# A change to a kernel

A Trainium2 kernel in raw Bass. Each change is traced through the code before it is run; then its result is given, and at the end why.

## The inputs

From the reference program:

~~~python
kernel_name = 'mk_flamingo_gated_d1_seqx_r8_191c3a'
~~~

The reference program's inputs, by name, type and shape:

~~~text
x: float32 [64, 128, 128]
ctx_1024: float32 [64, 77, 128]
g_xattn: float32 [1]
g_ffn: float32 [1]
L0_xattn_wq: float32 [128, 128]
L0_xattn_wk: float32 [128, 128]
L0_xattn_wv: float32 [128, 128]
L0_ffn_Wr: float32 [128, 8]
L0_ffn_br: float32 [8]
L0_ffn_W1: float32 [8, 128, 256]
L0_ffn_b1: float32 [8, 256]
L0_ffn_W2: float32 [8, 256, 128]
L0_ffn_b2: float32 [8, 128]
~~~

## The kernel

This version passes the check below. Parts that the changes do not touch are left out, as marked.

~~~python
from contextlib import ExitStack
import concourse.bass as bass
from concourse import mybir
ALU = mybir.AluOpType
ACT = mybir.ActivationFunctionType
AXIS_X = mybir.AxisListType.X
F32 = mybir.dt.float32
BF16 = mybir.dt.bfloat16
U32 = mybir.dt.uint32
EPS = 1e-5
HEAD_ROWS = 32
ATT_LAG = 2
GROUP_LAG = 6
EXPERT_LAG = 7
def upper(ap):
    return ap.bitcast(BF16).rearrange("p (n t) -> p n t", t=2)[:, :, 1]
def due(count):
    return not isinstance(count, int) or count > 0
def flamingo_kernel(nc, x, ctx_t, g_xattn, g_ffn, wq_t, wkv_t, w_router, b_router, w1, b1, w2, b2, out):
    B, S, D = x.shape
    GROUPS, _, KEYS4 = ctx_t.shape
    NB = B // GROUPS
    KEYS = KEYS4 // NB
    KEYS_E = KEYS + KEYS % 2
    HEADS, DEPTH = 16, D // 16
    PER = 128 // HEAD_ROWS
    HG = HEADS // PER
    E = w_router.shape[1]
    HID = w1.shape[1] // E
    HC = HID // 128
    TOK = NB * S
    VW = 2 * DEPTH + 1
    SCALE = 1.0 / float(DEPTH) ** 0.5
    assert S == 128 and D == 128 and PER * HG == HEADS and E == 2 * NB
    SLOTS = B + EXPERT_LAG + 1
    BODY = 2 * NB
    FIRST = EXPERT_LAG + NB + 1
    LAST = B - NB
    assert (LAST - FIRST) % BODY == 0
    with ExitStack() as stack:
        def sb(name, shape, dt=F32):
            return stack.enter_context(nc.sbuf_tensor(name, shape, dt))
        def sem(name):
            return stack.enter_context(nc.semaphore(name))
# ... lines 45 to 75 left out
        xT1 = sb("xT1", [128, S])
        q_rows = [sb(f"q_rows{i}", [128, HEADS, HEAD_ROWS], BF16) for i in range(2)]
        k_rows = sb("k_rows", [KEYS_E, HEADS, HEAD_ROWS], BF16)
        v_cols = [sb(f"v_cols{i}", [KEYS, HEADS, VW], BF16) for i in range(4)]
        qT = [sb(f"qT{i}", [128, HG, S], BF16) for i in range(2)]
        qmT = sb("qmT", [128, HG, S], BF16)
        kT = [sb(f"kT{i}", [128, HG, PER, KEYS], BF16) for i in range(2)]
        neg_max = sb("neg_max", [128, HEADS])
        probs = [sb(f"probs{i}", [KEYS, PER * S]) for i in range(HG)]
        probs_lo = [sb(f"probs_lo{i}", [KEYS, PER * S], BF16) for i in range(HG)]
        o_sum = sb("o_sum", [128, HEADS, DEPTH])
        o_rden = sb("o_rden", [128, HEADS])
        o_norm = sb("o_norm", [128, HEADS, DEPTH])
        x1 = [sb(f"x1_{i}", [128, NB, D]) for i in range(2)]
        stats2 = sb("stats2", [128, 6])
# ... lines 91 to 118 left out
        def bank(name):
            return stack.enter_context(nc.psum_tensor(name, [128, 512], F32))
# ... lines 121 to 126 left out
        W_LOADS = 12
# ... lines 128 to 145 left out
        s_kTd, s_kTa = sem("kT_made_by_dve"), sem("kT_made_by_act")
        s_max = sem("max_made")
        s_mhi, s_mlo = sem("max_hi_made"), sem("max_lo_made")
        s_plo = sem("probs_lo_made")
        s_osum, s_orden, s_onorm, s_x1 = sem("o_sum_made"), sem("o_rden_made"), sem("o_norm_made"), sem("x1_made")
# ... lines 151 to 166 left out
        p_xT1, p_q, p_kv, p_qT, p_kT = (sem("pe_" + n) for n in ("xT1", "q", "kv", "qT", "kT"))
        p_max, p_qmT, p_st, p_pv = (sem("pe_" + n) for n in ("max_scores", "qmT", "scores", "values"))
        p_f1, p_f2 = sem("pe_hidden"), sem("pe_expert")
        p_xT2, p_rt = sem("pe_xT2"), sem("pe_router")
        ROUTE = 7
        FILLS = 13
        def kt_view(rows):
            return bank_b[:].bitcast(BF16)[rows, 0:HG * 80].rearrange("p (h k) -> p h k", h=HG)[:, :, 0:KEYS]
        def slots(eng, slot):
            for s in range(FIRST):
                slot(s, s, 0)
            with eng.Fori(0, (LAST - FIRST) // BODY) as it:
                for n in range(FIRST, FIRST + BODY):
                    slot(it * BODY + n, n, it)
            for s in range(LAST, SLOTS):
                slot(s, s, 0)
        def active(s, lag):
            return not isinstance(s, int) or 0 <= s - lag < B
        def group_of(n, it, lag):
            return it * (BODY // NB) + (n - lag) // NB
        def group_at(s, n, it, lag):
            if (n - lag) % NB != 0 or not active(s, lag):
                return None
            return group_of(n, it, lag)
        block = stack.enter_context(nc.Block())
        @block.sync
# ... lines 193 to 196 left out
            def load(g, par):
                if due(NB * (g - 1)):
                    sp.wait_ge(s_x1, NB * (g - 1))
                sp.dma_start(x_in[par][:], x_g[g]).then_inc(s_x[par], 16)
                if due(NB * (g - 1)):
                    sp.wait_ge(p_kv, NB * (g - 1))
                sp.dma_start(ctx_in[par][:], ctx_g[g]).then_inc(s_ctx[par], 16)
            def store(g):
                sp.wait_ge(s_acc, E * (g + 1))
                sp.dma_start(out_g[g], result[:]).then_inc(s_out, 16)
# ... lines 207 to 232 left out
        def _(pe):
            mm = nc.tensor.matmul
            def x1_transpose(b, n):
                if due(b):
                    pe.wait_ge(s_qT, b)
                pe.wait_ge(s_xn1, b + 1)
                nc.tensor.transpose(bank_a[:, 0:S], xn1[n % 2][:], ident[:]).then_inc(p_xT1, 1)
            def project_q(b):
                pe.wait_ge(s_xT1, b + 1)
                mm(bank_a[:, 0:D], xT1[:], wq_sb[:], start=True, stop=True).then_inc(p_q, 1)
            def project_kv(b, n, it):
                if due(16 * (it + n // BODY + 1)):
                    pe.wait_ge(s_ctx[(n // NB) % 2], 16 * (it + n // BODY + 1))
                if due(b - 1):
                    pe.wait_ge(s_qmT, b - 1)
                if isinstance(b, int) and b >= 1:
                    if due(b):
                        pe.wait_ge(s_kTd, b)
                    if due(b):
                        pe.wait_ge(s_kTa, b)
                mm(bank_b[0:KEYS, 0:2 * D], ctx_in[(n // NB) % 2][:, n % NB, :], wkv_sb[:],
                   start=True, stop=True).then_inc(p_kv, 1)
            def transpose_q(b, n, it):
                pe.wait_ge(s_qlo, b + 1)
                if due(b - 1):
                    pe.wait_ge(s_mclr, b - 1)
                g = group_at(b, n, it, GROUP_LAG)
                if g is not None:
                    pe.wait_ge(s_xT2, g + 1)
                view = bank_a[:].bitcast(BF16)
                for h in range(HG):
                    last = nc.tensor.transpose(view[:, h * S:(h + 1) * S],
                                               q_rows[n % 2][:, h * PER:(h + 1) * PER, :], ident_b[:])
                last.then_inc(p_qT, 1)
            def transpose_k(b, n, it):
                pe.wait_ge(s_klo, b + 1)
                pe.wait_ge(s_vlo, b + 1)
                g = group_at(b, n, it, EXPERT_LAG)
                if g is not None:
                    pe.wait_ge(s_logit0, g + 1)
                view = bank_b[:].bitcast(BF16)
                for h in range(HG):
                    last = nc.tensor.transpose(view[:, h * 80:h * 80 + KEYS_E],
                                               k_rows[:, h * PER:(h + 1) * PER, :],
                                               ident_b[0:KEYS_E, 0:KEYS_E])
                last.then_inc(p_kT, 1)
            def max_scores(b, n, h):
                pe.wait_ge(s_qT, b + 1)
                pe.wait_ge(s_kTd, b + 1)
                pe.wait_ge(s_kTa, b + 1)
                if h < 2:
                    if due(HG * (b - 1) + 3 + h):
                        pe.wait_ge(s_exp, HG * (b - 1) + 3 + h)
                else:
                    if due(HG * b + h - 1):
                        pe.wait_ge(s_max, HG * b + h - 1)
                mm(score_bank[h % 2][:, 0:PER * KEYS], qT[n % 2][:, h, :],
                   kT[n % 2][:, h, :, :], start=True, stop=True).then_inc(p_max, 1)
            def transpose_qm(b, n):
                pe.wait_ge(s_mlo, b + 1)
                made = min(b + 2, B) if isinstance(b, int) else b + 2
                pe.wait_ge(s_kTd, made)
                pe.wait_ge(s_kTa, made)
                view = bank_b[:].bitcast(BF16)
                for h in range(HG):
                    last = nc.tensor.transpose(view[:, h * S:(h + 1) * S],
                                               q_rows[n % 2][:, h * PER:(h + 1) * PER, :], ident_b[:])
                last.then_inc(p_qmT, 1)
            def scores(b, n, h):
                pe.wait_ge(s_qmT, b + 1)
                if h < 2:
                    pe.wait_ge(s_max, HG * b + h + 3)
                else:
                    if due(HG * b + h - 1):
                        pe.wait_ge(s_exp, HG * b + h - 1)
                for j in range(PER):
                    last = mm(score_bank[h % 2][0:KEYS, j * S:(j + 1) * S], kT[n % 2][:, h, j, :],
                              qmT[:, h, :], start=(j == 0), stop=True, skip_group_check=True)
                last.then_inc(p_st, 1)
            def values(b, n, h):
                if h == 0:
                    if due(b):
                        pe.wait_ge(s_osum, b)
                    if due(b):
                        pe.wait_ge(s_orden, b)
                pe.wait_ge(s_plo, HG * b + h + 1)
                hi = upper(probs[h][:])
                for j in range(PER):
                    head = h * PER + j
                    o = o_bank[:, head * VW:(head + 1) * VW]
                    v = v_cols[n % 4][:, head, :]
                    mm(o, hi[:, j * S:(j + 1) * S], v, start=(head == 0), stop=False,
                       skip_group_check=True)
                    last = mm(o, probs_lo[h][:, j * S:(j + 1) * S], v, start=False, stop=True,
                              skip_group_check=True)
                last.then_inc(p_pv, 1)
            def x2_transpose(g, s):
                pe.wait_ge(s_xn2, g + 1)
                if isinstance(s, int) and s >= B:
                    pass
                else:
                    pe.wait_ge(s_qlo, s + 1)
                if isinstance(s, int) and s >= B:
                    pe.wait_ge(s_qT, B)
                for i in range(NB):
                    last = nc.tensor.transpose(bank_a[:, i * S:(i + 1) * S], xn2[:, i, :], ident[:])
                last.then_inc(p_xT2, 1)
            def route(g, s, par):
                pe.wait_ge(s_xlo, g + 1)
                pe.wait_ge(s_xmid, g + 1)
                pe.wait_ge(s_wr, 6)
                if isinstance(s, int) and s >= B:
                    pe.wait_ge(s_qmT, B)
                    pe.wait_ge(s_kTd, B)
                    pe.wait_ge(s_kTa, B)
                else:
                    pe.wait_ge(s_klo, s + 1)
                    pe.wait_ge(s_vlo, s + 1)
                hi = upper(xT2[par][:])
                for i in range(NB):
                    cut = slice(i * S, (i + 1) * S)
                    o = bank_b[:, i * 3 * E:(i + 1) * 3 * E]
                    mm(o, hi[:, cut], wr3[:], start=(i == 0), stop=False, skip_group_check=True)
                    mm(o, xT2_mid[par][:, cut], wr3[:], start=False, stop=False, skip_group_check=True)
                    last = mm(o, xT2_lo[:, cut], wr3[:], start=False, stop=True, skip_group_check=True)
                last.then_inc(p_rt, 1)
            def hidden_part(t, m, par, g):
                if m == 0:
                    pe.wait_ge(s_xT2, g + 1)
                    if isinstance(g, int) and g == 0:
                        pe.wait_ge(s_wlo, 2)
                if due(t - 1):
                    pe.wait_ge(s_relu, t - 1)
                cut = slice(m * 128, (m + 1) * 128)
                o = hidden_bank[m % 2][:]
                w_hi = upper(w1_sb[:])
                mm(o, w_hi[:, cut], upper(xT2[par][:]), start=True, stop=False)
                mm(o, w1_lo[:, cut], upper(xT2[par][:]), start=False, stop=False)
                if m == 0:
                    pe.wait_ge(s_xmid, g + 1)
                mm(o, w_hi[:, cut], xT2_mid[par][:], start=False, stop=True).then_inc(p_f1, 1)
            def expert_out(e, m, tokens):
                if tokens[0] == 0:
                    if due(e):
                        pe.wait_ge(s_gated, e)
                    pe.wait_ge(s_hlo, HC * (e + 1))
                    if isinstance(e, int) and e == 0:
                        pe.wait_ge(s_b2, 5)
                    bias = b2_split[:, None, m * D:(m + 1) * D].to_broadcast([96, NB, D])
                    mm(y_bank[:], ones_b[:], bias, start=True, stop=False, skip_group_check=True)
                w_hi = upper(w2_sb[:])
                for i in tokens:
                    cut = slice(i * S, (i + 1) * S)
                    for c in range(HC):
                        k = (HC * m + c) % 4
                        w = slice((HC * m + c) * D, (HC * m + c + 1) * D)
                        hi = upper(hidden[k][:])
                        mm(y_bank[:, cut], hi[:, cut], w_hi[:, w], start=False, stop=False,
                           skip_group_check=True)
                        mm(y_bank[:, cut], hi[:, cut], w2_lo[:, w], start=False, stop=False,
                           skip_group_check=True)
                        last = mm(y_bank[:, cut], hidden_lo[k][:, cut], w_hi[:, w], start=False,
                                  stop=(c == HC - 1), skip_group_check=True)
                if tokens[-1] == NB - 1:
                    last.then_inc(p_f2, 1)
            def slot(s, n, it):
                a, b, c = active(s, 0), active(s, 1), active(s, ATT_LAG)
                f = active(s, EXPERT_LAG)
                u = s - EXPERT_LAG
                m0 = 2 * ((n - EXPERT_LAG) % NB)
                par = ((n - EXPERT_LAG) // NB) % 2
                prev = not isinstance(s, int) or 1 <= u <= B
                g2 = group_at(s, n, it, GROUP_LAG)
                gr = group_at(s, n, it, EXPERT_LAG)
                def h_part(k):
                    if f:
                        hidden_part(4 * u + k, 2 * m0 + k, par, group_of(n, it, EXPERT_LAG))
                def y_part(which, tokens):
                    if (prev if which < 0 else f):
                        expert_out(2 * u + which, (m0 + which) % E, tokens)
                if a:
                    x1_transpose(s, n)
                h_part(0)
                if c:
                    transpose_qm(s - 2, n)
                h_part(1)
                if c:
                    scores(s - 2, n, 0)
                    scores(s - 2, n, 1)
                if a:
                    project_q(s)
                y_part(-1, [0, 1])
                if c:
                    scores(s - 2, n, 2)
                if a:
                    project_kv(s, n, it)
                y_part(-1, [2, 3])
                if c:
                    scores(s - 2, n, 3)
                    values(s - 2, n - 2, 0)
                h_part(2)
                if g2 is not None:
                    x2_transpose(g2, s)
                if c:
                    values(s - 2, n - 2, 1)
                if b:
                    max_scores(s - 1, n - 1, 0)
                h_part(3)
                if c:
                    values(s - 2, n - 2, 2)
                if b:
                    max_scores(s - 1, n - 1, 1)
                if gr is not None:
                    route(gr, s, par)
                if a:
                    transpose_q(s, n, it)
                y_part(0, [0, 1])
                if c:
                    values(s - 2, n - 2, 3)
                if b:
                    max_scores(s - 1, n - 1, 2)
                if a:
                    transpose_k(s, n, it)
                y_part(0, [2, 3])
                if b:
                    max_scores(s - 1, n - 1, 3)
            pe.wait_ge(s_w, 16 * W_LOADS)
            pe.wait_ge(s_ident, 2)
            pe.wait_ge(s_fill, FILLS)
            slots(pe, slot)
        @block.scalar
        def _(act):
            copy = nc.scalar.copy
            def exp_scores(b, n, h):
                act.wait_ge(p_st, HG * b + h + 1)
                if due(HG * (b - 1) + h + 1):
                    act.wait_ge(p_pv, HG * (b - 1) + h + 1)
                nc.scalar.activation(probs[h][:], score_bank[h % 2][0:KEYS, 0:PER * S], ACT.Exp,
                                     scale=SCALE).then_inc(s_exp, 1)
            def relu(u, m0, k):
                t, e, m = 4 * u + k, 2 * u + k // HC, m0 + k
                act.wait_ge(p_f1, t + 1)
                if due(e - 1):
                    act.wait_ge(p_f2, e - 1)
                nc.scalar.activation(hidden[m % 4][:], hidden_bank[m % 2][:], ACT.Relu,
                                     bias=b1_sb[:, m:m + 1]).then_inc(s_relu, 1)
            def slot(s, n, it):
                a, c = active(s, 0), active(s, ATT_LAG)
                f = active(s, EXPERT_LAG)
                u = s - EXPERT_LAG
                m0 = 4 * ((n - EXPERT_LAG) % NB)
                g2 = group_at(s, n, it, GROUP_LAG)
                gr = group_at(s, n, it, EXPERT_LAG)
                if a:
                    act.wait_ge(p_xT1, s + 1)
                    if due(s):
                        act.wait_ge(p_q, s)
                    copy(xT1[:], bank_a[:, 0:S]).then_inc(s_xT1, 1)
                if f:
                    relu(u, m0, 0)
                if c:
                    if due(s - 1):
                        act.wait_ge(p_qmT, s - 1)
                    if due(HG * (s - 2)):
                        act.wait_ge(p_st, HG * (s - 2))
                    copy(qmT[:].rearrange("p h s -> p (h s)"),
                         bank_b[:].bitcast(BF16)[:, 0:HG * S]).then_inc(s_qmT, 1)
                if f:
                    relu(u, m0, 1)
                if c:
                    exp_scores(s - 2, n, 0)
                    exp_scores(s - 2, n, 1)
                if a:
                    act.wait_ge(p_q, s + 1)
                    if due(s - 1):
                        act.wait_ge(p_qmT, s - 1)
                    q = bank_a[:, 0:D].rearrange("p (h d) -> p h d", h=HEADS)
                    copy(q_rows[n % 2][:, :, 0:2 * DEPTH].rearrange("p h (t d) -> p h t d", t=2),
                         q.unsqueeze(2).to_broadcast([128, HEADS, 2, DEPTH])).then_inc(s_qhi, 1)
                if c:
                    exp_scores(s - 2, n, 2)
                if a:
                    act.wait_ge(p_kv, s + 1)
                    if due(s):
                        act.wait_ge(p_kT, s)
                    k = bank_b[0:KEYS, 0:D].rearrange("p (h d) -> p h d", h=HEADS)
                    k_out = k_rows[0:KEYS, :, 0:4 * DEPTH].rearrange("p h (t d) -> p h t d", t=4)
                    copy(k_out[:, :, 0:4:2, :][:, :, 0:2, :],
                         k.unsqueeze(2).to_broadcast([KEYS, HEADS, 2, DEPTH])).then_inc(s_khi, 1)
                    if due(HG * (s - 3)):
                        act.wait_ge(p_pv, HG * (s - 3))
                    v = bank_b[0:KEYS, D:2 * D].rearrange("p (h d) -> p h d", h=HEADS)
                    copy(v_cols[n % 4][:, :, 0:DEPTH], v).then_inc(s_vhi, 1)
                if c:
                    exp_scores(s - 2, n, 3)
                if f:
                    relu(u, m0, 2)
                if g2 is not None:
                    par = ((n - GROUP_LAG) // NB) % 2
                    act.wait_ge(p_xT2, g2 + 1)
                    if due(E * HC * (g2 - 1)):
                        act.wait_ge(p_f1, E * HC * (g2 - 1))
                    copy(xT2[par][:], bank_a[:]).then_inc(s_xT2, 1)
                if f:
                    relu(u, m0, 3)
                if a:
                    act.wait_ge(p_qT, s + 1)
                    if due(HG * (s - 1)):
                        act.wait_ge(p_max, HG * (s - 1))
                    copy(qT[n % 2][:].rearrange("p h s -> p (h s)"),
                         bank_a[:].bitcast(BF16)[:, 0:HG * S]).then_inc(s_qT, 1)
                if g2 is not None:
                    act.wait_ge(s_xrest, g2 + 1)
                    copy(xT2_mid[par][:], xT2_rest[:]).then_inc(s_xmid, 1)
                if gr is not None:
                    act.wait_ge(s_route, ROUTE * gr + 3)
                    nc.scalar.activation(gap_exp[:], top_gap[:], ACT.Exp).then_inc(s_gexp, 1)
                if a:
# ... lines 551 to 562 left out
        def _(dve):
            V = nc.vector
            def norm1_stats(g, par, loads):
                dve.wait_ge(s_x[par], 16 * loads)
                if due(g):
                    dve.wait_ge(s_mv1, g)
                for i in range(NB):
                    last = V.bn_stats(stats1[:, i, :], x_in[par][:, i, :])
                last.then_inc(s_st1, 1)
            def norm1_mean(g, par):
                for i in range(NB):
                    last = V.bn_aggr(mv1[par][:, i, :], stats1[:, i, :])
                last.then_inc(s_mv1, 1)
                dve.wait_ge(s_mv1, g + 1)
                if due(g):
                    dve.wait_ge(s_rstd1, g)
                V.tensor_scalar_add(ve1[:], mv1[par][:, :, 1], EPS).then_inc(s_ve1, 1)
            def norm1(b, n, g):
                i, par = n % NB, (n // NB) % 2
                dve.wait_ge(s_rstd1, g + 1)
                if due(b - 1):
                    dve.wait_ge(p_xT1, b - 1)
                V.tensor_scalar(xn1[n % 2][:], x_in[par][:, i, :], mv1[par][:, i, 0:1],
                                rstd1[par][:, i:i + 1], ALU.subtract, ALU.mult).then_inc(s_xn1, 1)
            def probs_low(b, h):
                dve.wait_ge(s_exp, HG * b + h + 1)
                if due(HG * (b - 1) + h + 1):
                    dve.wait_ge(p_pv, HG * (b - 1) + h + 1)
                V.tensor_tensor(probs_lo[h][:], probs[h][:], upper(probs[h][:]),
                                ALU.subtract).then_inc(s_plo, 1)
            def head_max(b, h):
                dve.wait_ge(p_max, HG * b + h + 1)
                if h == 0:
                    if due(b):
                        dve.wait_ge(s_mlo, b)
                V.tensor_reduce(neg_max[:, h * PER:(h + 1) * PER],
                                score_bank[h % 2][:, 0:PER * KEYS].rearrange("p (j k) -> p j k", j=PER),
                                AXIS_X, ALU.max, negate=True).then_inc(s_max, 1)
            def gate_expert(e, m, par, g):
                dve.wait_ge(p_f2, e + 1)
                if due(e - m % 2):
                    dve.wait_ge(s_acc, e - m % 2)
                if m == 0:
                    dve.wait_ge(s_gates, g + 1)
                V.tensor_tensor(gated[m % 2][:], y_bank[:].rearrange("p (i d) -> p i d", i=NB),
                                gates[par][:, :, m:m + 1].to_broadcast([128, NB, D]),
                                ALU.mult).then_inc(s_gated, 1)
            def route(g, par):
                r0 = ROUTE * g
                dve.wait_ge(p_rt, g + 1)
                if due(r0):
                    dve.wait_ge(s_route, r0)
                V.tensor_reduce(logits0[:], bank_b[:, 0:NB * 3 * E].rearrange(
                    "p (i t e) -> p i e t", i=NB, t=3), AXIS_X, ALU.add).then_inc(s_logit0, 1)
                dve.wait_ge(s_logit0, g + 1)
                if due(g):
                    dve.wait_ge(s_gates, g)
                V.tensor_tensor(logits[:], logits0[:], br_sb[:, None, :].to_broadcast([128, NB, E]),
                                ALU.add).then_inc(s_route, 1)
            def route_top(g):
                r0 = ROUTE * g
                for i in range(NB):
                    last = V.max(top8[:, i, :], logits[:, i, :])
                last.then_inc(s_route, 1)
                dve.wait_ge(s_route, r0 + 2)
                if due(g):
                    dve.wait_ge(s_gexp, g)
                V.tensor_tensor(top_gap[:], top8[:, :, 1], top8[:, :, 0],
                                ALU.subtract).then_inc(s_route, 1)
                for i in range(NB):
                    last = V.max_index(top8_at[:, i, :], top8[:, i, :], logits[:, i, :])
                last.then_inc(s_route, 1)
                dve.wait_ge(s_route, r0 + 4)
                V.tensor_tensor(first[:], expert_no[:], top8_at[:, :, 0:1].to_broadcast([128, NB, E]),
                                ALU.is_equal)
                V.tensor_tensor(second[:], expert_no[:], top8_at[:, :, 1:2].to_broadcast([128, NB, E]),
                                ALU.is_equal).then_inc(s_route, 1)
            def route_gates(g, par):
                r0 = ROUTE * g
                dve.wait_ge(s_gexp, g + 1)
                V.tensor_scalar_add(gap_one[:], gap_exp[:], 1.0).then_inc(s_route, 1)
                dve.wait_ge(s_route, r0 + 6)
                V.reciprocal(gap_inv[:], gap_one[:]).then_inc(s_route, 1)
                dve.wait_ge(s_route, r0 + 7)
                dve.wait_ge(s_tanh, 1)
                V.tensor_scalar(gate1[:], gap_inv[:], tanh_g[:, 1:2], None, ALU.mult).then_inc(s_gate, 1)
                dve.wait_ge(s_gate, 4 * g + 1)
                V.tensor_tensor(gate2[:], gate1[:], gap_exp[:], ALU.mult).then_inc(s_gate, 1)
                V.tensor_tensor(first_g[:], first[:], gate1[:].unsqueeze(2).to_broadcast([128, NB, E]),
                                ALU.mult).then_inc(s_gate, 1)
                dve.wait_ge(s_gate, 4 * g + 2)
                V.tensor_tensor(second_g[:], second[:], gate2[:].unsqueeze(2).to_broadcast([128, NB, E]),
                                ALU.mult).then_inc(s_gate, 1)
                dve.wait_ge(s_gate, 4 * g + 4)
                if due(E * (g - 1)):
                    dve.wait_ge(s_gated, E * (g - 1))
                V.tensor_tensor(gates[par][:], first_g[:], second_g[:], ALU.add).then_inc(s_gates, 1)
            def slot(s, n, it):
                a, b, c = active(s, 0), active(s, 1), active(s, ATT_LAG)
                u = s - EXPERT_LAG
                m0 = 2 * ((n - EXPERT_LAG) % NB)
                par = ((n - EXPERT_LAG) // NB) % 2
                loop = not isinstance(s, int)
                g2 = group_at(s, n, it, GROUP_LAG)
                gr = group_at(s, n, it, EXPERT_LAG)
                cb, cn = s - 2, n - 2
                c_par = (cn // NB) % 2
                if loop or 1 <= u <= B:
                    gate_expert(2 * u - 2, (m0 - 2) % E, ((n - 1 - EXPERT_LAG) // NB) % 2,
                                group_of(n, it, EXPERT_LAG + 1))
                if g2 is not None:
                    dve.wait_ge(s_mv2, NB * (g2 + 1))
                    if due(g2):
                        dve.wait_ge(s_rstd2, g2)
                    p2 = ((n - GROUP_LAG) // NB) % 2
                    V.tensor_scalar_add(ve2[:], mv2[p2][:, :, 1], EPS).then_inc(s_ve2, 1)
                if (loop or 0 <= s + 1 < B):
                    norm1(s + 1, n + 1, group_of(n, it, -1))
                if c:
                    probs_low(cb, 0)
                    probs_low(cb, 1)
                if a:
                    dve.wait_ge(s_qhi, s + 1)
                    V.tensor_tensor(q_rows[n % 2][:, :, 2 * DEPTH:3 * DEPTH],
                                    bank_a[:, 0:D].rearrange("p (h d) -> p h d", h=HEADS),
                                    q_rows[n % 2][:, :, 0:DEPTH], ALU.subtract).then_inc(s_qlo, 1)
                if g2 is not None:
                    dve.wait_ge(s_rstd2, g2 + 1)
                    if due(g2):
                        dve.wait_ge(p_xT2, g2)
                    for i in range(NB):
                        last = V.tensor_scalar(xn2[:, i, :], x1[p2][:, i, :], mv2[p2][:, i, 0:1],
                                               rstd2[:, i:i + 1], ALU.subtract, ALU.mult)
                    last.then_inc(s_xn2, 1)
                if loop or 1 <= u <= B:
                    gate_expert(2 * u - 1, (m0 - 1) % E, ((n - 1 - EXPERT_LAG) // NB) % 2,
                                group_of(n, it, EXPERT_LAG + 1))
                if c:
                    probs_low(cb, 2)
                if a:
                    dve.wait_ge(s_khi, s + 1)
                    dve.wait_ge(s_vhi, s + 1)
                    V.tensor_tensor(k_rows[0:KEYS, :, DEPTH:2 * DEPTH],
                                    bank_b[0:KEYS, 0:D].rearrange("p (h d) -> p h d", h=HEADS),
                                    k_rows[0:KEYS, :, 0:DEPTH], ALU.subtract).then_inc(s_klo, 1)
                    V.tensor_tensor(v_cols[n % 4][:, :, DEPTH:2 * DEPTH],
                                    bank_b[0:KEYS, D:2 * D].rearrange("p (h d) -> p h d", h=HEADS),
                                    v_cols[n % 4][:, :, 0:DEPTH], ALU.subtract).then_inc(s_vlo, 1)
                if c:
                    probs_low(cb, 3)
                if gr is not None:
                    route(gr, par)
                if g2 is not None:
                    dve.wait_ge(s_xT2, g2 + 1)
                    if due(g2):
                        dve.wait_ge(s_xmid, g2)
                    if due(g2):
                        dve.wait_ge(s_xlo, g2)
                    V.tensor_tensor(xT2_rest[:], xT2[p2][:], upper(xT2[p2][:]),
                                    ALU.subtract).then_inc(s_xrest, 1)
                if gr is not None:
                    dve.wait_ge(s_route, ROUTE * gr + 1)
                if b:
                    head_max(s - 1, 0)
                if gr is not None:
                    route_top(gr)
                if b:
                    head_max(s - 1, 1)
                if c:
                    dve.wait_ge(p_pv, HG * (cb + 1))
                    if due(cb):
                        dve.wait_ge(s_onorm, cb)
                    o = o_bank[:, 0:HEADS * VW].rearrange("p (h v) -> p h v", h=HEADS)
                    V.tensor_reduce(o_sum[:], o[:, :, 0:2 * DEPTH].rearrange("p h (t d) -> p h d t", t=2),
                                    AXIS_X, ALU.add).then_inc(s_osum, 1)
                    V.reciprocal(o_rden[:], o[:, :, 2 * DEPTH]).then_inc(s_orden, 1)
                if b:
                    head_max(s - 1, 2)
                if c:
                    dve.wait_ge(s_osum, cb + 1)
                    dve.wait_ge(s_orden, cb + 1)
                    if due(cb):
                        dve.wait_ge(s_x1, cb)
                    V.tensor_tensor(o_norm[:], o_sum[:], o_rden[:].unsqueeze(2).to_broadcast(
                        [128, HEADS, DEPTH]), ALU.mult).then_inc(s_onorm, 1)
                if b:
                    head_max(s - 1, 3)
                if c:
                    dve.wait_ge(s_onorm, cb + 1)
                    dve.wait_ge(s_tanh, 1)
                    if cn % NB == 0:
                        if due(E * group_of(n, it, ATT_LAG) - 2 * E + 1):
                            dve.wait_ge(s_acc, E * group_of(n, it, ATT_LAG) - 2 * E + 1)
                    V.scalar_tensor_tensor(out=x1[c_par][:, cn % NB, :],
                                           in0=o_norm[:].rearrange("p h d -> p (h d)"),
                                           scalar=tanh_g[:, 0:1], in1=x_in[c_par][:, cn % NB, :],
                                           op0=ALU.mult, op1=ALU.add).then_inc(s_x1, 1)
                if b:
                    bb, q = s - 1, q_rows[(n - 1) % 2]
                    dve.wait_ge(s_max, HG * (bb + 1))
                    V.tensor_copy(q[:, :, 3 * DEPTH], neg_max[:]).then_inc(s_mhi, 1)
                    dve.wait_ge(s_mhi, bb + 1)
                    V.tensor_tensor(q[:, :, 3 * DEPTH + 1], neg_max[:], q[:, :, 3 * DEPTH],
                                    ALU.subtract).then_inc(s_mlo, 1)
                if c:
                    dve.wait_ge(s_x1, cb + 1)
                    if due(cb):
                        dve.wait_ge(s_mv2, cb)
                    V.bn_stats(stats2[:], x1[c_par][:, cn % NB, :]).then_inc(s_st2, 1)
                norm_next = n % NB == 1 and (loop or s < B - NB)
                if norm_next:
                    norm1_stats(group_of(n, it, 0) + 1, (n // NB + 1) % 2, it + (n // NB + 1) // 2 + 1)
                if gr is not None:
                    route_gates(gr, par)
                if c:
                    dve.wait_ge(s_st2, cb + 1)
                if norm_next:
                    if due(group_of(n, it, 0) + 2):
                        dve.wait_ge(s_st1, group_of(n, it, 0) + 2)
                    if due(NB * group_of(n, it, 0)):
                        dve.wait_ge(s_xn1, NB * group_of(n, it, 0))
                if a:
                    dve.wait_ge(p_kT, s + 1)
                    if due(HG * (s - 1)):
                        dve.wait_ge(p_st, HG * (s - 1))
                    for j in range(PER // 2, PER):
                        r = slice(HEAD_ROWS * j, HEAD_ROWS * (j + 1))
                        last = V.tensor_copy(kT[n % 2][r, :, j, :], kt_view(r))
                    last.then_inc(s_kTd, 1)
                if c:
                    V.bn_aggr(mv2[c_par][:, cn % NB, :], stats2[:]).then_inc(s_mv2, 1)
                if norm_next:
                    norm1_mean(group_of(n, it, 0) + 1, (n // NB + 1) % 2)
            dve.wait_ge(s_w, 16 * W_LOADS)
            norm1_stats(0, 0, 1)
            dve.wait_ge(s_st1, 1)
            norm1_mean(0, 0)
            V.tensor_tensor(wr_rest[:], wr_sb[:], upper(wr_sb[:]), ALU.subtract).then_inc(s_wr, 1)
            V.tensor_copy(wr3[:, 0, :], upper(wr_sb[:])).then_inc(s_wr, 1)
            dve.wait_ge(s_wr, 2)
            V.tensor_tensor(wr_rest2[:], wr_rest[:], upper(wr_rest[:]), ALU.subtract).then_inc(s_wr, 1)
            V.tensor_copy(wr3[:, 1, :], upper(wr_rest[:])).then_inc(s_wr, 1)
            dve.wait_ge(s_wr, 4)
            V.tensor_copy(wr3[:, 2, :], wr_rest2[:]).then_inc(s_wr, 2)
            dve.wait_ge(s_fill, FILLS)
            norm1(0, 0, 0)
            slots(dve, slot)
        @block.gpsimd
        def _(pool):
            G = nc.gpsimd
            def hidden_low(u, m0, k):
                t, e, m = 4 * u + k, 2 * u + k // HC, 2 * m0 + k
                pool.wait_ge(s_relu, t + 1)
                if due(e - 1):
                    pool.wait_ge(p_f2, e - 1)
                G.tensor_tensor(hidden_lo[m % 4][:], hidden[m % 4][:], upper(hidden[m % 4][:]),
                                ALU.subtract).then_inc(s_hlo, 1)
            def add_expert(e, m, par, g):
                pool.wait_ge(s_gated, e + 1)
                if due(e):
                    pool.wait_ge(s_acc, e)
                if m == 0:
                    src = x1[par]
                    pool.wait_ge(s_x1, NB * (g + 1))
                else:
                    src = acc
                if m == E - 1:
                    if due(16 * g):
                        pool.wait_ge(s_out, 16 * g)
                    dst = result
                else:
                    dst = acc
                G.tensor_tensor(dst[:], gated[m % 2][:], src[:], ALU.add).then_inc(s_acc, 1)
            def slot(s, n, it):
                f = active(s, EXPERT_LAG)
                u = s - EXPERT_LAG
                m0 = 2 * ((n - EXPERT_LAG) % NB)
                loop = not isinstance(s, int)
                g2 = group_at(s, n, it, GROUP_LAG)
                prev = loop or 1 <= u <= B
                p_par = ((n - 1 - EXPERT_LAG) // NB) % 2
                p_g = group_of(n, it, EXPERT_LAG + 1)
                if g2 is not None:
                    pool.wait_ge(s_ve2, g2 + 1)
                    if due(g2):
                        pool.wait_ge(s_xn2, g2)
                    G.tensor_tensor(rstd2[:], ve2[:], power[:], ALU.pow).then_inc(s_rstd2, 1)
                if prev:
                    add_expert(2 * u - 2, (m0 - 2) % E, p_par, p_g)
                if f:
                    hidden_low(u, m0, 0)
                if active(s, ATT_LAG):
                    if due(s - 1):
                        pool.wait_ge(p_qmT, s - 1)
                if f:
                    hidden_low(u, m0, 1)
                if active(s, ATT_LAG):
                    G.memset(q_rows[n % 2][:, :, 3 * DEPTH:3 * DEPTH + 2], 0.0).then_inc(s_mclr, 1)
                if prev:
                    add_expert(2 * u - 1, (m0 - 1) % E, p_par, p_g)
                if f:
                    hidden_low(u, m0, 2)
                    hidden_low(u, m0, 3)
                if g2 is not None:
                    pool.wait_ge(s_xmid, g2 + 1)
                    if due(g2):
                        pool.wait_ge(p_rt, g2)
                    G.tensor_tensor(xT2_lo[:], xT2_rest[:], xT2_mid[((n - GROUP_LAG) // NB) % 2][:],
                                    ALU.subtract).then_inc(s_xlo, 1)
                if n % NB == 1 and (loop or s < B - NB):
                    rstd_of_norm1(group_of(n, it, 0) + 1, (n // NB + 1) % 2)
            def rstd_of_norm1(g, par):
                pool.wait_ge(s_ve1, g + 1)
                if due(NB * (g - 1)):
                    pool.wait_ge(s_xn1, NB * (g - 1))
                G.tensor_tensor(rstd1[par][:], ve1[:], power[:], ALU.pow).then_inc(s_rstd1, 1)
            G.memset(b2_rows[:], 0.0).then_inc(s_zero, 1)
            G.memset(ident[:], 0.0).then_inc(s_ident0, 1)
            G.memset(ident_b[:], 0.0).then_inc(s_ident0, 1)
            G.memset(power[:], -0.5).then_inc(s_fill, 1)
            pool.wait_ge(s_ident0, 2)
            for t in (ident, ident_b):
                G.affine_select(out=t[:], in_=t[:], compare_op=ALU.not_equal, fill=1.0, base=0,
                                pattern=[[-1, 128]], channel_multiplier=1).then_inc(s_ident, 1)
            for t in (*q_rows, *kT):
                G.memset(t[:], 0.0).then_inc(s_fill, 1)
            G.memset(k_rows[:], 0.0).then_inc(s_zero, 1)
            for t in v_cols:
                G.memset(t[:, :, 2 * DEPTH:VW], 1.0).then_inc(s_fill, 1)
            G.memset(ones_b[:], 1.0).then_inc(s_fill, 1)
            G.iota(expert_no[:], pattern=[[0, NB], [1, E]], base=0, channel_multiplier=0,
                   allow_small_or_imprecise_dtypes=True).then_inc(s_fill, 1)
            G.memset(b2_split[:], 0.0).then_inc(s_fill, 1)
            pool.wait_ge(s_zero, 2)
            G.memset(k_rows[:, :, 3 * DEPTH:3 * DEPTH + 2], 1.0).then_inc(s_fill, 1)
            pool.wait_ge(s_fill, FILLS)
            rstd_of_norm1(0, 0)
            pool.wait_ge(s_w, 16 * W_LOADS)
            G.tensor_tensor(w1_lo[:], w1_sb[:], upper(w1_sb[:]), ALU.subtract).then_inc(s_wlo, 1)
            G.tensor_tensor(w2_lo[:], w2_sb[:], upper(w2_sb[:]), ALU.subtract).then_inc(s_wlo, 1)
            G.tensor_tensor(b2_rest[:], b2_rows[:], upper(b2_rows[:]), ALU.subtract).then_inc(s_b2, 1)
            pool.wait_ge(s_b2, 1)
            G.tensor_tensor(b2_rest2[:], b2_rest[:], upper(b2_rest[:]), ALU.subtract).then_inc(s_b2, 1)
            pool.wait_ge(s_b2, 2)
            pool.wait_ge(s_b2, 2)
            G.tensor_copy(b2_split[0:1, :], upper(b2_rows[0:1, :])).then_inc(s_b2, 1)
            G.tensor_copy(b2_split[32:33, :], upper(b2_rest[32:33, :])).then_inc(s_b2, 1)
            G.tensor_copy(b2_split[64:65, :], b2_rest2[64:65, :]).then_inc(s_b2, 1)
            pool.wait_ge(s_b2, 5)
            slots(pool, slot)
def kernel(x, ctx_1024, g_xattn, g_ffn, L0_xattn_wq, L0_xattn_wk, L0_xattn_wv, L0_ffn_Wr, L0_ffn_br,
           L0_ffn_W1, L0_ffn_b1, L0_ffn_W2, L0_ffn_b2):
    import numpy as np
    import concourse.bacc as bacc
    from concourse.bass_utils import run_bass_kernel_spmd
    x = np.asarray(x)
    ctx = np.asarray(ctx_1024)
    B, K, D = ctx.shape
    E, _, H = np.asarray(L0_ffn_W1).shape
# ... lines 922 to 936 left out
    aps = [nc.dram_tensor(k, v.shape, mybir.dt.from_np(v.dtype), kind="ExternalInput").ap()
           for k, v in arrays.items()]
    out = nc.dram_tensor("out", x.shape, F32, kind="ExternalOutput").ap()
# ... lines 940 to 943 left out
~~~

## The check

Each version is built for the chip and then run in the instruction-level simulator with its race detector on. The run must end, and the outputs must be finite and agree with the reference within bounds. A version can fail by a data race, a semaphore race, a deadlock, NaN or inf, wrong values, a read of memory that it has not written, or a refusal by the build. The simulator fills memory that was never written with NaN and refuses most reads of bytes that still belong to an earlier tile.

## Change 1, to the kernel above

~~~diff
--- before.py
+++ after.py
@@ -410,9 +410,9 @@
                 def y_part(which, tokens):
                     if (prev if which < 0 else f):
                         expert_out(2 * u + which, (m0 + which) % E, tokens)
+                h_part(0)
                 if a:
                     x1_transpose(s, n)
-                h_part(0)
                 if c:
                     transpose_qm(s - 2, n)
                 h_part(1)
@@ -430,18 +430,20 @@
                 if c:
                     scores(s - 2, n, 3)
                     values(s - 2, n - 2, 0)
+                if b:
+                    max_scores(s - 1, n - 1, 0)
                 h_part(2)
                 if g2 is not None:
                     x2_transpose(g2, s)
                 if c:
                     values(s - 2, n - 2, 1)
                 if b:
-                    max_scores(s - 1, n - 1, 0)
+                    max_scores(s - 1, n - 1, 1)
                 h_part(3)
                 if c:
                     values(s - 2, n - 2, 2)
                 if b:
-                    max_scores(s - 1, n - 1, 1)
+                    max_scores(s - 1, n - 1, 2)
                 if gr is not None:
                     route(gr, s, par)
                 if a:
@@ -450,12 +452,10 @@
                 if c:
                     values(s - 2, n - 2, 3)
                 if b:
-                    max_scores(s - 1, n - 1, 2)
+                    max_scores(s - 1, n - 1, 3)
                 if a:
                     transpose_k(s, n, it)
                 y_part(0, [2, 3])
-                if b:
-                    max_scores(s - 1, n - 1, 3)
             pe.wait_ge(s_w, 16 * W_LOADS)
             pe.wait_ge(s_ident, 2)
             pe.wait_ge(s_fill, FILLS)
@@ -483,13 +483,13 @@
                 m0 = 4 * ((n - EXPERT_LAG) % NB)
                 g2 = group_at(s, n, it, GROUP_LAG)
                 gr = group_at(s, n, it, EXPERT_LAG)
+                if f:
+                    relu(u, m0, 0)
                 if a:
                     act.wait_ge(p_xT1, s + 1)
                     if due(s):
                         act.wait_ge(p_q, s)
                     copy(xT1[:], bank_a[:, 0:S]).then_inc(s_xT1, 1)
-                if f:
-                    relu(u, m0, 0)
                 if c:
                     if due(s - 1):
                         act.wait_ge(p_qmT, s - 1)
@@ -676,8 +676,6 @@
                         dve.wait_ge(s_rstd2, g2)
                     p2 = ((n - GROUP_LAG) // NB) % 2
                     V.tensor_scalar_add(ve2[:], mv2[p2][:, :, 1], EPS).then_inc(s_ve2, 1)
-                if (loop or 0 <= s + 1 < B):
-                    norm1(s + 1, n + 1, group_of(n, it, -1))
                 if c:
                     probs_low(cb, 0)
                     probs_low(cb, 1)
@@ -710,6 +708,8 @@
                                     v_cols[n % 4][:, :, 0:DEPTH], ALU.subtract).then_inc(s_vlo, 1)
                 if c:
                     probs_low(cb, 3)
+                if (loop or 0 <= s + 1 < B):
+                    norm1(s + 1, n + 1, group_of(n, it, -1))
                 if gr is not None:
                     route(gr, par)
                 if g2 is not None:
@@ -747,6 +747,13 @@
                         [128, HEADS, DEPTH]), ALU.mult).then_inc(s_onorm, 1)
                 if b:
                     head_max(s - 1, 3)
+                if b:
+                    bb, q = s - 1, q_rows[(n - 1) % 2]
+                    dve.wait_ge(s_max, HG * (bb + 1))
+                    V.tensor_copy(q[:, :, 3 * DEPTH], neg_max[:]).then_inc(s_mhi, 1)
+                    dve.wait_ge(s_mhi, bb + 1)
+                    V.tensor_tensor(q[:, :, 3 * DEPTH + 1], neg_max[:], q[:, :, 3 * DEPTH],
+                                    ALU.subtract).then_inc(s_mlo, 1)
                 if c:
                     dve.wait_ge(s_onorm, cb + 1)
                     dve.wait_ge(s_tanh, 1)
@@ -757,19 +764,12 @@
                                            in0=o_norm[:].rearrange("p h d -> p (h d)"),
                                            scalar=tanh_g[:, 0:1], in1=x_in[c_par][:, cn % NB, :],
                                            op0=ALU.mult, op1=ALU.add).then_inc(s_x1, 1)
-                if b:
-                    bb, q = s - 1, q_rows[(n - 1) % 2]
-                    dve.wait_ge(s_max, HG * (bb + 1))
-                    V.tensor_copy(q[:, :, 3 * DEPTH], neg_max[:]).then_inc(s_mhi, 1)
-                    dve.wait_ge(s_mhi, bb + 1)
-                    V.tensor_tensor(q[:, :, 3 * DEPTH + 1], neg_max[:], q[:, :, 3 * DEPTH],
-                                    ALU.subtract).then_inc(s_mlo, 1)
                 if c:
                     dve.wait_ge(s_x1, cb + 1)
                     if due(cb):
                         dve.wait_ge(s_mv2, cb)
                     V.bn_stats(stats2[:], x1[c_par][:, cn % NB, :]).then_inc(s_st2, 1)
-                norm_next = n % NB == 1 and (loop or s < B - NB)
+                norm_next = n % NB == 2 and (loop or s < B - NB)
                 if norm_next:
                     norm1_stats(group_of(n, it, 0) + 1, (n // NB + 1) % 2, it + (n // NB + 1) // 2 + 1)
                 if gr is not None:
@@ -869,7 +869,7 @@
                         pool.wait_ge(p_rt, g2)
                     G.tensor_tensor(xT2_lo[:], xT2_rest[:], xT2_mid[((n - GROUP_LAG) // NB) % 2][:],
                                     ALU.subtract).then_inc(s_xlo, 1)
-                if n % NB == 1 and (loop or s < B - NB):
+                if n % NB == 2 and (loop or s < B - NB):
                     rstd_of_norm1(group_of(n, it, 0) + 1, (n // NB + 1) % 2)
             def rstd_of_norm1(g, par):
                 pool.wait_ge(s_ve1, g + 1)
~~~

### Trace

1. Hunks in diff order.
- PE `slot`: `h_part(0)` goes ahead of `x1_transpose` (`hidden_bank`, `bank_a`; `p_f1`, `p_xT1`).
- PE: the four `max_scores(s - 1, ...)` calls each move earlier (`score_bank`, `p_max`; waits on `s_exp`, `s_max`). h=0 now precedes `h_part(2)`, h=1 precedes `h_part(3)`, h=2 precedes `route`, h=3 precedes `transpose_k`.
- ACT: `relu(u, m0, 0)` goes ahead of the `xT1` copy.
- DVE: `norm1(s + 1)` moves after `probs_low(cb, 3)` (`xn1`, `s_xn1`).
- DVE: the max hi/lo block moves ahead of the `x1` write (`q_rows`, `s_mhi`, `s_mlo`).
- DVE and Pool: the next group's norm1 statistics move from `n % NB == 1` to `== 2` (`stats1`, `mv1`, `ve1`, `rstd1`).

2. Constants. Token lists `[0, 1]`, `[2, 3]` and `tokens[-1] == NB - 1` fix NB = 4, so E = 8 and FIRST = 7 + 4 + 1 = 12. HG = 16 / 4 = 4. LAST = B - 4 with (B - 16) divisible by 8, and the prologue covers slots 0 to 11, so B is at least 16.

3. `h_part(0)` first. It waits only on `s_xT2`, `s_relu`, `s_xmid`, and at g = 0 on `s_wlo`. At slot 7, `s_xT2 >= 1` and `s_xmid >= 1` come from ACT in slot 6. The ACT swap matches: `relu` waits `p_f1 >= 4u+1`, which PE now issues before `p_xT1`. Its `p_f2 >= 2u - 1` is met by `y_part(0)` of the previous slot. No cycle here.

4. `max_scores` h = 0 and 1. The waits are `s_exp >= HG * (b - 1) + 3 + h` with b = s - 1. At slot 5 that is 4*3+3 = 15 and 16, the exponentials of heads 2 and 3 of batch 3. PE has issued `scores` 2 and 3 earlier in the slot, and ACT's exponentials do not wait on the later PE work. The `score_bank` overwrites are ordered by that count.

5. `max_scores` h = 2. It waits `s_max >= HG * b + h - 1` = 4b + 1, that is, `head_max(b, 0)` complete. Does DVE reach `head_max(s - 1, 0)` without PE work now placed behind this call? In slots 1 to 5 DVE's preceding waits are `p_max`, probs and projection counts, all issued earlier by PE.
In slot 6, g2 is live: DVE waits `s_xT2 >= 1` before `head_max(5, 0)`. That needs PE's `x2_transpose(0)`, still ahead of `max_scores` 2. Slot 6 goes through.

6. Slot 7: (7 - EXPERT_LAG) % 4 = 0 and s - 7 = 0 is active, so gr = 0. The batch s - 1 = 6 is below B, so b is true. PE order is now `max_scores(6, 6, 2)`, then `route(0, 7, par)`. The former waits `s_max >= 4*6 + 1` = 25. After slot 6 `s_max` stands at 24, and only `head_max(6, 0)` can make it 25.

7. DVE in slot 7: `probs_low(cb, 3)`, `norm1(8)`, then `route(gr, par)`, whose first line is `dve.wait_ge(p_rt, g + 1)` = 1. `head_max(s - 1, 0)` stands after it in the same stream. `p_rt` is raised only by `last.then_inc(p_rt, 1)` in PE's `route`, behind the blocked `max_scores`. PE waits for DVE's 25 and DVE waits for PE's 1; each stream is in program order, so neither moves. In the version before, `route` came after h = 1 and before h = 2, and h = 1 waits only on `s_exp`. The cycle is therefore closed by this hunk and depends on no timing.

8. h = 3 before `transpose_k`: it waits for `head_max(b, 1)`, which follows `route_top`; the printed waits there do not include `p_kT`. No second cycle appears.

9. Could another fault come first, in slots 0 to 6?
- `norm1` later: `p_xT1 >= b - 1` still protects `xn1`, and `x1_transpose` waits `s_xn1 >= b + 1`.
- Max block earlier: its waits `s_max` and `s_mhi` moved with it; `q_rows` is read by `transpose_q(b)` before `p_qT`, hence before `s_qT`, `p_max` and `s_max`. Ordered.
- Statistics at slot 2: `norm1_stats(1, 1, 1)` waits `s_x[1] >= 16`, and `norm1_mean` waits `s_xn1` through the retained lines. `rstd_of_norm1(1)` in Pool slot 2 waits `s_ve1 >= 2`. `norm1(4)` in slot 3 waits `s_rstd1 >= 2`, after DVE raised `s_ve1` in slot 2. No cycle.
- Group 2's reload of `x_in[0]` waits `s_x1 >= 4`, after all its `norm1` reads.

10. Parts of kernel and ACT's slot are left out, but no unseen line can raise `p_rt` or `s_max` in the place of these instructions without breaking their printed counts. Forecast: the run stops in slot 7, with PE on `s_max >= 25` and DVE on `p_rt >= 1`. This is certain on every schedule, and the earlier slots show no race.

Verdict before the run: it deadlocks (chance of passing: 2 in 100).

### Result

The version deadlocked.

~~~text
DeadlockException: Deadlock detected!
simulate(): machine quiescent with 9 timeline(s) still parked — deadlock:
  Core 0: PE waits for DVE, DVE waits for PE.
  The program has branches, so an instruction said to be still to come may never run.
  Core 0: PE is stuck at I-866 (Matmult, kernel.py:289): max_made (Sem128) is 24 and must be >= 25. DVE I-6614 (TensorReduce, kernel.py:598) would add 1, but comes 3 instructions after I-6608, where DVE is stuck; 71 more instructions would add to it.
  Core 0: DVE is stuck at I-6608 (TensorReduce, kernel.py:615): pe_router (Sem170) is 0 and must be >= 1. PE I-883 (Matmult, kernel.py:357) would add 1, but comes 14 instructions after I-866, where PE is stuck; 5 more instructions would add to it.
  Core 0: ACT is stuck at I-5122 (EventSemaphore, just before kernel.py:542): pe_qT (Sem161) is 7 and must be >= 8. PE I-889 (Matmult, kernel.py:264) would add 1, but comes 19 instructions after I-866, where PE is stuck; 16 more instructions would add to it.
  Core 0: SP is stuck at I-74 (DMACopy, kernel.py:200): x1_made (Sem135) is 5 and must be >= 8. DVE I-6648 (TensorScalarPtr, kernel.py:763) would add 1, but comes 26 instructions after I-6608, where DVE is stuck; 18 more instructions would add to it.
  Core 0: PL is stuck at I-8378 (EventSemaphore, just before kernel.py:835): expert_gated (Sem145) is 0 and must be >= 1. D
~~~

## Trying a fix

Steps 5 to 7 hold: PE stops at `max_made` 24, needing 25; DVE stops at `pe_router` 0, needing 1. Each increment lies behind the other's wait. PE's `route` must precede `max_scores` h = 2; this preserves the earlier placement before `transpose_q` and DVE's order.

~~~diff
--- before.py
+++ after.py
@@ -443,8 +443,8 @@
                 if c:
                     values(s - 2, n - 2, 2)
+                if gr is not None:
+                    route(gr, s, par)
                 if b:
                     max_scores(s - 1, n - 1, 2)
-                if gr is not None:
-                    route(gr, s, par)
                 if a:
                     transpose_q(s, n, it)
~~~

PE can raise `p_rt` after `s_klo`, `s_vlo` and the residue counts, none of which needs `max_scores` 2. DVE then reaches `head_max` 0 and supplies 25. Head 3 needs `head_max` 1, whose preceding waits have earlier producers. No count or allocation changes. The remaining risk is a later fault hidden by the first stop, especially around the moved statistics or ACT's left-out lines; the printed orders show none. Chance of passing: 90 in 100.

The patched version passed the check.

The run confirms that placing PE's `route` before `max_scores` h = 2 removes the deadlock and that no other fault shows under the check; it was not run on a chip. The patch cures the fault. It gives up one part of the change, the placing of h = 2 ahead of `route`, and keeps the other moves. The try's "must precede" holds only while DVE keeps its order: moving `head_max` 0 ahead of DVE's `route` would be another place to mend, which no run tested.

## Why change 1 failed

The deciding rule is in the code's wait counts: on each engine the wait stands before the instruction that would release the other. Before the change, PE's `route` came ahead of h = 2, the first `max_scores` call of a slot that needs that slot's `head_max`. The Trainium skill's architecture page says that engines have their own instruction streams and synchronize only through semaphores, and its page on debugging hangs lists unsatisfiable waits, so a chip would hang too.

The trace in hindsight. Steps 6 and 7 decided it.

Step 5, "DVE's preceding waits are `p_max`, probs and projection counts, all issued earlier by PE": `norm1` also waits on `s_rstd1`, raised by Pool, and on `p_xT1`. The probs and projection waits include `s_exp`, `s_qhi`, `s_khi` and `s_vhi`, which ACT raises, not PE.

Step 7, "h = 1 waits only on `s_exp`": `max_scores` also waits on `s_qT`, `s_kTd` and `s_kTa`, met by the previous slot's work. Step 4's "The waits are `s_exp >= HG * (b - 1) + 3 + h`" leaves out the same three.

Step 9, "`norm1_mean` waits `s_xn1` through the retained lines": in slot 2 the value is `NB * 0` = 0, so `due` drops the wait; it first appears in slot 6 with 4.

The stop in slot 7 shows that the earlier slots were passed; the patched version keeps the other moves and passes.

To carry over. When an instruction that waits on another engine's count is moved ahead of one that raises a count, check whether the other engine needs that second count, directly or through a third engine, before it can raise the first. Check this in each kind of slot, those with conditional work included.
